# A change to a kernel

A Trainium2 kernel in raw Bass. Each change is traced through the code before it is run; then its result is given, and at the end why.

## The inputs

From the reference program:

~~~python
kernel_name = 'mk_xattn_ffn_d2_seqx_r8_52f7ee'
~~~

The reference program's inputs, by name, type and shape:

~~~text
x: float32 [8, 256, 128]
ctx_1024: float32 [8, 256, 128]
mask_Bx1xSxS2_ik1: int32 [8, 1, 256, 256]
L0_xattn_Wq: float32 [128, 128]
L0_xattn_bq: float32 [128]
L0_xattn_Wk: float32 [128, 128]
L0_xattn_bk: float32 [128]
L0_xattn_Wv: float32 [128, 128]
L0_xattn_bv: float32 [128]
L0_xattn_Wo: float32 [128, 128]
L0_xattn_bo: float32 [128]
L0_ffn_w1: float32 [512, 128]
L0_ffn_conv_w: float32 [512, 1, 3]
L0_ffn_conv_b: float32 [512]
L0_ffn_w2: float32 [128, 512]
L1_xattn_Wq: float32 [128, 128]
L1_xattn_bq: float32 [128]
L1_xattn_Wk: float32 [128, 128]
L1_xattn_bk: float32 [128]
L1_xattn_Wv: float32 [128, 128]
L1_xattn_bv: float32 [128]
L1_xattn_Wo: float32 [128, 128]
L1_xattn_bo: float32 [128]
L1_ffn_router_w: float32 [8, 128]
L1_ffn_fc1_w: float32 [8, 512, 128]
L1_ffn_fc2_w: float32 [8, 128, 512]
~~~

## The kernel

This version passes the check below. Parts that the changes do not touch are left out, as marked.

~~~python
import numpy as np
import concourse.bass as bass
from concourse import mybir
from contextlib import ExitStack
# ... lines 5 to 10 stand in the diff
ACT = mybir.ActivationFunctionType
AX = mybir.AxisListType
P = 128
DMA = 16
LN_EPS = 1e-5
QUANT_EPS = 1e-5
ROUND = 1.5 * 2.0 ** 23
MASK_A, MASK_B = 625.0 * 512.0, 3125.0
assert MASK_A * MASK_B == 1e9
STEPS = {
    "pv": (5, 5),
    "router": (None, 1),
    "ctx": (1, 1),
    "max1": (0, 2),
    "qk": (3, 3),
    "v": (7, 5),
    "mask": (None, 8),
    "max0": (11, 11),
    "x": (10, 15),
    "outT": (2, 3),
    "normT": (5, 7),
    "y": (8, 8),
    "a_log": (None, 0),
    "a_ctx": (2, 1),
    "a_max1": (0, 1),
    "a_out1": (0, 0),
    "a_qk": (3, 3),
    "a_v": (8, 6),
    "a_norm": (6, 7),
    "a_out0": (9, 9),
    "a_mask": (None, 7),
    "a_max0": (11, 11),
    "a_x": (9, 15),
    "d_norm": (3, 3),
    "d_qk": (5, 4),
    "d_res": (9, 9),
    "d_ln": (11, 12),
# ... lines 48 to 50 left out
def build(nc, inp, out):
    NB, S, D = inp["mask"].shape[1], inp["mask"].shape[4], inp["x"].shape[2]
    NT = S // P
# ... lines 54 to 77 left out
    with ExitStack() as ctx:
# ... lines 79 to 91 left out
        BANKS_HEAD = (0, 2)
# ... lines 93 to 102 left out
        minus_half = sb("minus_half", [P, NB * NT])
# ... lines 104 to 157 left out
        e_base = sb("e_base", [P, E])
        r_log = [sb(f"r_log{r}", [P, NT, E]) for r in range(2)]
        r_top = sb("r_top", [P, NT, 8])
        r_idx = sb("r_idx", [P, NT, 8], U32)
        r_gap = sb("r_gap", [P, NT])
        r_pick = sb("r_pick", [P, 2, NT, E])
        r_member = [sb(f"r_member{r}", [P, NT, E], BF16) for r in range(2)]
        r_before = [sb(f"r_before{r}", [P, NT + 1, E], BF16) for r in range(2)]
        r_rank = sb("r_rank", [P, NT + 1, E])
        r_place = sb("r_place", [P, NT, E])
        r_chosen = sb("r_chosen", [P, 2, NT, E])
        r_slot = sb("r_slot", [P, 2, NT], U32)
        NR = E + TILES
        t_num = sb("t_num", [1, NR], I32)
        t_iota = sb("t_iota", [1, NR])
        t_limit = sb("t_limit", [1, 2, NTT])
        t_upto = sb("t_upto", [1, E, E])
        t_cmp = sb("t_cmp", [1, E, NTT])
        t_sums = sb("t_sums", [1, E, E])
        t_count = sb("t_count", [1, 2, E])
        t_end = sb("t_end", [1, 2, E])
        t_done = sb("t_done", [1, 3, E])
        t_move = sb("t_move", [1, E])
        t_shift = sb("t_shift", [1, E])
        t_step = sb("t_step", [1, E])
        t_first = sb("t_first", [1, LATE])
        t_past = sb("t_past", [1, LATE, E - 1])
        t_prod = sb("t_prod", [1, LATE, E - 1])
        t_red = sb("t_red", [1, 2, LATE])
        t_tab = [sb(f"t_tab{w}", [1, 2, LATE], I32) for w in range(2)]
        x_ring = sb("x_ring", [P, RING, ROW])
        m_xT = sb("m_xT", [P, 2, P])
        m_w = sb("m_w", [P, WR, EH])
        m_h = sb("m_h", [P, 2, EC, P])
        y_back = k_blocks[0][:, :, :, :].rearrange("p s j k -> p (s j k)").bitcast(F32).rearrange(
            "p (g k f) -> p g k f", g=NG, k=2)
# ... lines 194 to 199 stand in the diff
        fa_last = sb("fa_last", [P, NT])
        xn_all = probs[:, 0, :, :, :].rearrange("p j k q -> p (j k q)").rearrange("p (n d) -> p n d", d=D)
        q_dram = [nc.dram_tensor(f"q_dram{r}", (H, HR, S), F32).ap() for r in range(2)]
        k_dram = [nc.dram_tensor(f"k_dram{r}", (H, 3 * DH, S), F32).ap() for r in range(2)]
        slots_dram = nc.dram_tensor("slots_dram", (SLOTS, ROW), F32).ap()
        y_dram = nc.dram_tensor("y_dram", (2 * NTOK, D), F32).ap()
        held = sem("held")
        x_loaded = [sem(f"x_loaded{part}") for part in range(3)]
        ctx_loaded = [sem("ctx_loaded0"), sem("ctx_loaded1")]
        wqk_loaded, wvo_loaded, w1_loaded = sem("wqk_loaded"), sem("wvo_loaded"), sem("w1_loaded")
        bias_loaded, bo_loaded = sem("bias_loaded"), sem("bo_loaded")
        ffn_loaded, conv_loaded = sem("ffn_loaded"), sem("conv_loaded")
        minus_loaded = [sem("minus_loaded0"), sem("minus_loaded1")]
        experts_loaded = sem("experts_loaded")
        x_rest = sem("x_rest")
        v_ready = sem("v_ready")
        zero_stored = sem("zero_stored")
        out_stored = sem("out_stored")
        const_ready = sem("const_ready")
        cast_ready = sem("cast_ready")
        stack_zeroed = [sem("stack_zeroed0"), sem("stack_zeroed1")]
        bias_ready, bo_sum = sem("bias_ready"), sem("bo_sum")
        x_biased = sem("x_biased")
        wq_scaled = sem("wq_scaled")
        f_stat, f_tern = sem("f_stat"), sem("f_tern")
        consts = sem("consts")
        class Ln:
            def __init__(self, n):
                self.st = sem(n + "_ln_stats")
                self.rstd = sem(n + "_ln_rstd")
                self.xn = sem(n + "_ln_xn")
                if n in ("a0", "f0"):
                    self.q = sem(n + "_ln_quant")
                self.xT = sem(n + "_ln_xT")
                if n != "a1":
                    self.xs = sem(n + "_ln_xT_sb")
        class Att:
            def __init__(self, n):
                s = lambda x: sem(n + "_" + x)
                self.qk_ps, self.qk_hi, self.qk_lo = s("qk_ps"), s("qk_hi"), s("qk_lo")
                self.to_dram = s("to_dram")
                self.stack = [s("stack_half0"), s("stack_half1")]
                self.v_ps, self.v_sb = s("v_ps"), s("v_sb")
                self.s_ps, self.s_max = s("s_ps"), s("s_max")
# ... lines 244 to 258 left out
                self.r_gap, self.r_half, self.r_w = s("router_gap"), s("router_tanh"), s("router_weight")
# ... lines 260 to 263 left out
        ln_pre, ln_a0, ln_f0, ln_a1 = Ln("pre"), Ln("a0"), Ln("f0"), Ln("a1")
        att = [Att("a0"), Att("a1")]
        fa_kept = sem("fa_kept")
        h_ps, h_act = sem("h_ps"), sem("h_act")
        h_mid, h_conv = sem("h_mid"), sem("h_conv")
        g_ps, g_stat, g_round, g_int = sem("g_ps"), sem("g_stat"), sem("g_round"), sem("g_int")
# ... lines 270 to 282 left out
        def bodies(eng, body, part, between={}):
# ... lines 284 to 299 left out
        def misc_bank(l, b):
            if l == 1 and isinstance(b, int) and b < 0:
                return BANKS_HEAD[b + 2]
# ... lines 303 to 319 left out
        def pre_apply(eng, part, applied):
            for n in PRE_TILES[part]:
                last = eng.tensor_scalar(xn_all[:, n, :], x_res[:, n, :], ln_mv[:, n, 0:1], ln_rstd[:, n:n + 1],
                                         ALU.subtract, ALU.mult)
            last.then_inc(applied, 1)
        def ln_stats(eng, s, b, produced):
# ... lines 326 to 330 left out
            if s is ln_f0 and b > 0:
# ... lines 332 to 335 left out
        def ln_power(eng, s, b):
# ... lines 337 to 339 left out
            eng.tensor_tensor(ln_rstd[:, 0:NT], ln_ve[:, 0:NT], minus_half[:, 0:NT], ALU.pow).then_inc(s.rstd, 1)
        def ln_apply(eng, s, b, add_bias=None):
            eng.wait_ge(s.rstd, b * 2 + 2)
            eng.wait_ge(s.xT, b)
            for i in range(NT):
                last = eng.tensor_scalar(xn[:, i, :], x_tile(b, i), ln_mv[:, i, 0:1], ln_rstd[:, i:i + 1],
                                         ALU.subtract, ALU.mult)
# ... lines 347 to 358 left out
        def quantise_rows(eng, s, b):
            hold(eng, s.q, b * 6 + 3)
            for i in range(NT):
                last = eng.tensor_scalar(xn[:, i, :], xn[:, i, :], qa[:, i, 2:3], ROUND, ALU.mult, ALU.add)
            last.then_inc(s.q, 1)
            hold(eng, s.q, b * 6 + 4)
            eng.tensor_scalar(xn[:, :, :], xn[:, :, :], ROUND + 127.0, ROUND - 128.0, ALU.min, ALU.max).then_inc(s.q, 1)
            hold(eng, s.q, b * 6 + 5)
            for i in range(NT):
                last = eng.tensor_scalar(xn[:, i, :], xn[:, i, :], ROUND, qa[:, i, 1:2], ALU.subtract, ALU.mult)
# ... lines 369 to 376 left out
            q_src = q_dram[r].rearrange("(s j) w q -> (j w) s q", j=HPS)
            eng.dma_start(q_stack[r][:, sets, :].bitcast(F32), q_src[:, sets, :]).then_inc(a.stack[half], DMA)
            for j in range(HPS):
                k_src = k_dram[r].rearrange("(s j) w q -> j w s q", j=HPS)[j]
                eng.dma_start(k_blocks[r][j * HR + DH:(j + 1) * HR, sets, j, :].bitcast(F32),
                              k_src[:, sets, :]).then_inc(a.stack[half], DMA)
        def parts_store(eng, a, r):
            eng.dma_start(q_dram[r][:, DH:HR, :].rearrange("h w q -> h (w q)"),
                          qk_parts[:, 0:3, :].bitcast(F32).rearrange("p t q -> p (t q)")).then_inc(a.to_dram, DMA)
            eng.dma_start(k_dram[r][:, :, :].rearrange("h w q -> h (w q)"),
                          qk_parts[:, 3:6, :].bitcast(F32).rearrange("p t q -> p (t q)")).then_inc(a.to_dram, DMA)
        def max_loads(eng, a, b, r, half):
            eng.wait_ge(a.mT_sb, b * 2 + half + 1)
            for part in range(2):
                eng.dma_start(q_stack[r][part:part + (HPS - 1) * HR + 1:HR, 2 * half:2 * half + 2, :].bitcast(F32),
                              maxT[part * HPS:(part + 1) * HPS, half, :, :]).then_inc(a.m_in[half], DMA)
        def mask_load(eng, a, b):
            eng.dma_start(mask_in[:, :, :, :], inp["mask"][:, b, :, :, :]).then_inc(a.k_in, DMA)
        def minus_load(eng, r):
            for j in range(HPS):
                rows_j = slice(j * HR, j * HR + 2)
                eng.dma_start(k_blocks[r][rows_j, :, j, :].bitcast(F32),
                              minus[rows_j, None, :].to_broadcast([2, SETS, S])).then_inc(minus_loaded[r], DMA)
        def in_packs(s):
            return len([j for j in range(TILES) if j // PACK % PACKS == s])
        def pack_landed(j):
            g = j // PACK
            return landed[g % PACKS], (g // PACKS * PACK + min(PACK, TILES - g * PACK)) * DMA
        def table_values(eng, part, row):
            n = (EARLY, LATE)[part]
            top = ((E - 1) * EW, SLOTS - P)[row]
            _, values = nc.values_load_multi_w_load_instructions(
                t_tab[part][0:1, row, 0:n], engines=[eng.engine], min_val=0, max_val=top,
                skip_runtime_bounds_check_because="sums of counts that add up to two for each token")
            return values
        def attention_sync(eng, l, part, between={}):
# ... lines 413 to 419 stand in the diff
                elif l == 1 and two_ahead(l, b) and after(b, -1):
                    eng.wait_ge(a.k_q, b + 2)
                    eng.wait_ge(a.k_k, b + 2)
                    mask_load(eng, a, b + 2)
                if exists(b + 1) and (l == 1 or after(b, -1)):
                    if exists(b - 1):
                        eng.wait_ge(a.t_ps, b * 16)
                    stack_loads(eng, a, b + 1, 1 - r, 1)
                if exists(b):
                    max_loads(eng, a, b, r, 1)
                if two_ahead(l, b):
                    eng.wait_ge(a.qk_lo, b + 3)
                    if after(b, -1):
                        for half in range(2):
                            eng.wait_ge(a.stack[half], (b + 1) * 5 * DMA)
                    else:
                        for half in range(2):
                            eng.wait_ge(att[0].stack[half], NB * 5 * DMA)
                    parts_store(eng, a, r)
                    hold(eng, a.to_dram, (b + 3) * 2 * DMA)
                    if exists(b):
# ... lines 441 to 446 stand in the diff
            bodies(eng, body, part, between)
        @block.sync
        def _(eng):
            def x_load(part):
                t = slice(part * NT, (part + 1) * NT if part < 2 else NB * NT)
                eng.dma_start(x_res[:, t, :], inp["x"][:, t, :]).then_inc(x_loaded[part], DMA)
            a = att[0]
            x_load(0)
            eng.dma_start(b_all[:, :], inp["b"]).then_inc(bias_loaded, DMA)
            x_load(1)
            eng.wait_ge(const_ready, 2)
            for r in range(2):
                eng.dma_start(q_dram[r][:, 0:DH, :], zeros[:, :]).then_inc(zero_stored, DMA)
            x_load(2)
            eng.dma_start(w_all[:, 2:4, :], inp["w"][:, 2:4, :]).then_inc(wvo_loaded, DMA)
            eng.wait_ge(const_ready, 3)
            eng.wait_ge(stack_zeroed[0], 2)
            minus_load(eng, 0)
            eng.dma_start(w_all[:, 4:8, :], inp["w"][:, 4:8, :]).then_inc(w1_loaded, DMA)
            eng.dma_start(bo_all[:, :, :].rearrange("p l d -> p (l d)"),
                          inp["bo"].partition_broadcast(P)).then_inc(bo_loaded, DMA)
            eng.dma_start(ffn_w[:, :, :], inp["ffn_w"]).then_inc(ffn_loaded, DMA)
            eng.wait_ge(a.qk_lo, 1)
            parts_store(eng, a, 0)
            eng.wait_ge(zero_stored, 2 * DMA)
            hold(eng, a.to_dram, 2 * DMA)
            for half in range(2):
                stack_loads(eng, a, 0, 0, half)
            eng.wait_ge(stack_zeroed[1], 2)
            minus_load(eng, 1)
            eng.wait_ge(a.qk_lo, 2)
            parts_store(eng, a, 1)
            eng.dma_start(ctxT[:, 2:NB, :], inp["ctxT"][:, 2:NB, :]).then_inc(ctx_loaded[1], DMA)
            hold(eng, a.to_dram, 4 * DMA)
            eng.wait_ge(a.stack[0], 5 * DMA)
            stack_loads(eng, a, 1, 1, 0)
            eng.dma_start(conv[:, :, :], inp["conv"]).then_inc(conv_loaded, DMA)
            eng.dma_start(conv_rows[:, :, :].rearrange("p k h -> p (k h)"),
# ... lines 485 to 490 stand in the diff
                              [P, SLOTS // P // RING, RING * ROW])).then_inc(zero_stored, DMA)
            eng.dma_start(experts[:, :], inp["experts"].rearrange("p e w f -> p (e w f)")).then_inc(experts_loaded, DMA)
            attention_sync(eng, 1, "head")
            attention_sync(eng, 1, "main 1")
            def rows_load(j, first):
                g = j // PACK
                if g >= PACKS and j % PACK == 0:
                    eng.wait_ge(y_out[g % PACKS], g // PACKS * PACK * DMA)
                eng.dma_start(x_ring[:, j % RING, :], slots_dram[bass.ds(first, P), :]).then_inc(landed[g % PACKS], DMA)
            a = att[1]
            eng.wait_ge(t_ready, 1)
            firsts = table_values(eng, 0, 1)
            eng.wait_ge(a.scattered, EARLY_B * 2 * NT * DMA)
            for j in range(EARLY):
                rows_load(j, firsts[j])
            eng.wait_ge(t_ready, 2)
            firsts = table_values(eng, 1, 1)
            eng.wait_ge(a.scattered, NB * 2 * NT * DMA)
            for j in range(EARLY, TILES):
                rows_load(j, firsts[j - EARLY])
            for s in range(PACKS):
                eng.wait_ge(y_out[s], in_packs(s) * DMA)
            y_src = y_dram.rearrange("(k p n) d -> p k (n d)", k=2, p=P)
            for g in range(NG):
                eng.dma_start(y_back[:, g, :, :], y_src[:, :, g * GT * D:(g + 1) * GT * D]).then_inc(landed[g], DMA)
            for g in range(NG):
                eng.wait_ge(y_added, 2 * g + 2)
                eng.dma_start(out[:, g * GT:(g + 1) * GT, :], x_res[:, g * GT:(g + 1) * GT, :]).then_inc(out_stored, DMA)
            eng.wait_ge(out_stored, NG * DMA)
        def route_members(eng, t, r):
            a = att[1]
            eng.wait_ge(a.r_top, 3 * t + 3)
            eng.tensor_tensor(r_gap[:, :], r_top[:, :, 0], r_top[:, :, 1], ALU.subtract).then_inc(a.r_gap, 1)
            if after(t, 0):
                eng.wait_ge(a.rank_ps, t)
            eng.tensor_tensor(r_member[r][:, :, :], r_pick[:, 0, :, :], r_pick[:, 1, :, :], ALU.add).then_inc(a.r_member, 1)
# ... lines 527 to 541 left out
        def route_weights(eng, t, r):
            a = att[1]
            eng.wait_ge(a.r_half, t + 1)
            for k in range(2):
                last = eng.tensor_scalar(rows[:, r, k, :, D + 1], r_gap[:, :], (0.5, -0.5)[k], 0.5, ALU.mult, ALU.add)
# ... lines 547 to 596 left out
        def attention_gpsimd(eng, l, part, between={}):
# ... lines 598 to 628 left out
            def max_parts(b, half):
# ... lines 630 to 636 left out
                eng.tensor_tensor(lo, src, hi.bitcast(F32), ALU.subtract).then_inc(a.m_split, 1)
            bodies(eng, body, part, between)
        @block.gpsimd
        def _(eng):
# ... lines 641 to 646 left out
            eng.memset(minus_half[:, :], -0.5).then_inc(const_ready, 1)
# ... lines 648 to 650 left out
            def pre_power(part):
# ... lines 652 to 655 left out
                eng.tensor_tensor(ln_rstd[:, t], ln_ve[:, t], minus_half[:, t], ALU.pow).then_inc(ln_pre.rstd, 1)
# ... lines 657 to 665 left out
            def ternary():
                eng.wait_ge(f_tern, 4)
                eng.wait_ge(conv_loaded, 3 * DMA)
                eng.tensor_scalar(ffn_w[:, :, :], ffn_w[:, :, :], ROUND, 1.0, ALU.subtract, ALU.min).then_inc(f_tern, 1)
# ... lines 670 to 706 left out
            for b in range(NB):
                ln_power(eng, ln_f0, b)
                ln_apply(eng, ln_f0, b, bo[1])
            attention_gpsimd(eng, 1, "main 1")
            moe_gpsimd(eng)
        def conv_middle(eng, b, r):
            eng.wait_ge(h_ps, b * 2 + 2)
            if after(b, 1):
                eng.wait_ge(h_act, 2 * (b - 1))
# ... lines 716 to 731 left out
        def ffn_silu(eng, b, r, half):
# ... lines 733 to 742 left out
            last.then_inc(h_act, 1)
        def pre_copy(eng, group, batches):
            eng.wait_ge(ln_pre.xT, group + 1)
            eng.activation(xnT_all[:, batches, :].rearrange("p b t -> p (b t)"),
                           ps[:, BANKS_PRE["x"][group], 0:(batches.stop - batches.start) * S], ACT.Copy).then_inc(ln_pre.xs, 1)
        def high_parts(eng, l, bank):
            for w, bias in enumerate((bq[l], bk[l])):
                last = eng.activation(qk_parts[:, 4 * w:4 * w + 2, :],
                                      ps[:, bank, None, w * S:(w + 1) * S].to_broadcast([P, 2, S]),
                                      ACT.Identity, bias=bias[:, 0:1])
            last.then_inc(att[l].qk_hi, 1)
# ... lines 754 to 780 left out
        def gap_tanh(eng, t):
            a = att[1]
            eng.wait_ge(a.r_gap, t + 1)
            eng.activation(r_gap[:, :], r_gap[:, :], ACT.Tanh, scale=0.5).then_inc(a.r_half, 1)
# ... lines 785 to 799 left out
        def attention_scalar(eng, l, part, between={}):
            a, at = att[l], AT[l]
            s = (ln_a0, ln_a1)[l]
            def body(b, r):
                for n in range(H):
                    if exists(b):
# ... lines 806 to 808 left out
                        eng.activation(probs[:, n // HPS % 2, n % HPS, :, :].rearrange("p k q -> p (k q)"),
                                       ps[:, head_bank(BANKS_T, n)[0], :], ACT.Exp).then_inc(a.p_sb, 1)
                    if l == 0 and n == at["a_x"] and exists(b - 2):
                        eng.wait_ge(s.xT, b - 1)
                        eng.activation(one(xnT_all, b - 2), ps[:, BANK_M, 0:S], ACT.Copy).then_inc(s.xs, 1)
# ... lines 814 to 831 left out
                    if n == at["a_qk"] and two_ahead(l, b):
                        eng.wait_ge(a.qk_ps, b + 3)
                        if after(b, -2):
                            eng.wait_ge(a.to_dram, (b + 2) * 2 * DMA)
# ... lines 836 to 876 left out
                               ACT.Silu).then_inc(m_act, 1)
            def y_copy(j):
                eng.wait_ge(m_y_ps, j + 1)
                eng.wait_ge(m_xT_ps, j + 1)
                eng.activation(x_ring[:, j % RING, 0:D], ps[:, BANK_Y[j % 2], 0:D], ACT.Copy,
                               scale=x_ring[:, j % RING, D + 1:D + 2]).then_inc(m_y_sb, 1)
            def step(j):
                if j + 2 < TILES:
                    token_copy(j + 2)
                if j + 1 < TILES:
                    silu(j + 1)
                y_copy(j)
            token_copy(0)
            eng.wait_ge(a.pv, NB * 4)
            eng.wait_ge(a.oT_ps, (NB - 1) * 2)
            eng.activation(o_raw[:, 1, :], ps[:, BANK_O[1], 0:S], ACT.Copy).then_inc(a.o_sb, 1)
            logits_copy(eng, NB - 2, 0)
            token_copy(1)
            silu(0)
            step(0)
            eng.wait_ge(a.nT_ps, NB)
            eng.activation(o_normT[:, :], ps[:, BANK_O[1], 0:S], ACT.Copy).then_inc(a.nT_sb, 1)
            gap_tanh(eng, NB - 2)
            step(1)
            rank_copy(eng, NB - 2)
            step(2)
            step(3)
            router_input(eng, NB - 1)
            step(4)
            logits_copy(eng, NB - 1, 1)
            step(5)
            step(6)
            gap_tanh(eng, NB - 1)
            rank_copy(eng, NB - 1)
            for j in range(7, TILES):
                step(j)
# ... lines 913 to 919 stand in the diff
            def int_copy(b):
                for i in range(NT):
                    eng.wait_ge(gi_ps, b * NT + NT)
                    eng.wait_ge(fy_ps, b)
                    eng.activation(f_intT[:, i, :, :].rearrange("p c t -> p (c t)"),
                                   ps[:, 6, i * 256:(i + 1) * 256].bitcast(BF16), ACT.Copy).then_inc(gi_sb, 1)
            def xT_copy(b):
                eng.wait_ge(ln_f0.xT, b + 1)
                eng.activation(one(xnT_all, b), ps[:, 6, 0:S], ACT.Copy).then_inc(ln_f0.xs, 1)
            def step(b, r):
                if exists(b + 1):
                    conv_middle(eng, b + 1, 1 - r)
                    ffn_silu(eng, b + 1, 1 - r, 0)
                if exists(b - 1):
                    int_copy(b - 1)
                if exists(b):
                    rounding(b)
                if exists(b + 1):
                    ffn_silu(eng, b + 1, 1 - r, 1)
                if exists(b - 2):
                    xT_copy(b - 2)
            a = att[1]
            ffn_steps(eng, step, {1: lambda: attention_scalar(eng, 0, "tail")})
            conv_middle(eng, NB - 2, 0)
            ffn_silu(eng, NB - 2, 0, 0)
            int_copy(NB - 4)
            rounding(NB - 3)
            ffn_silu(eng, NB - 2, 0, 1)
            eng.wait_ge(a.qk_ps, 1)
            high_parts(eng, 1, BANKS_HEAD[0])
            xT_copy(NB - 5)
            conv_middle(eng, NB - 1, 1)
            ffn_silu(eng, NB - 1, 1, 0)
            int_copy(NB - 3)
# ... lines 954 to 966 stand in the diff
            max_copy(eng, 1, 0, 0)
        @block.scalar
        def _(eng):
            eng.dma_start(w_all[:, 0:2, :], inp["w"][:, 0:2, :]).then_inc(wqk_loaded, DMA)
            eng.dma_start(ctxT[:, 0:2, :], inp["ctxT"][:, 0:2, :]).then_inc(ctx_loaded[0], DMA)
            def stack_zeros(half):
                eng.activation(k_blocks[1][:, 2 * half:2 * half + 2, :, :].rearrange("p s j q -> p (s j) q"),
                               zeros[:, None, :].to_broadcast([P, 2 * HPS, S]), ACT.Copy).then_inc(stack_zeroed[1], 1)
            a = att[0]
            eng.wait_ge(const_ready, 2)
            stack_zeros(0)
            eng.wait_ge(bias_loaded, DMA)
            eng.activation(b_all[:, 0:2], b_all[:, 0:2], ACT.Copy, scale=QSCALE).then_inc(bias_ready, 1)
            eng.wait_ge(wqk_loaded, DMA)
            eng.activation(wq[0], wq[0], ACT.Copy, scale=QSCALE).then_inc(wq_scaled, 1)
            pre_copy(eng, 0, slice(0, 1))
            eng.wait_ge(a.qk_ps, 1)
            eng.wait_ge(bias_ready, 1)
            high_parts(eng, 0, BANKS_PRE["qk"][0])
            pre_copy(eng, 1, slice(1, 2))
            stack_zeros(1)
            for l in range(2):
                eng.activation(bv_wide[:, l, :], zeros[:, 0:P], ACT.Identity, bias=bv[l][:, 0:1]).then_inc(bias_ready, 1)
            eng.wait_ge(a.qk_ps, 2)
            eng.wait_ge(a.to_dram, 2 * DMA)
            high_parts(eng, 0, BANKS_PRE["qk"][1])
            eng.wait_ge(w1_loaded, DMA)
            eng.activation(wq[1], wq[1], ACT.Copy, scale=QSCALE).then_inc(wq_scaled, 1)
            eng.wait_ge(f_tern, 2)
            for w in range(2):
                eng.activation(ffn_w[:, w, :], ffn_w[:, w, :], ACT.Copy, scale=wq_stat[:, 6 + w:7 + w],
                               bias=ROUND).then_inc(f_tern, 1)
            eng.wait_ge(v_ready, 4)
            attention_scalar(eng, 0, "main 0")
            ffn_scalar(eng)
            attention_scalar(eng, 1, "rest 1")
# ... lines 1003 to 1020 left out
        def residual_stats(eng, l, t):
# ... lines 1022 to 1025 left out
            else:
                eng.wait_ge(ln_f0.q, t + 1)
# ... lines 1028 to 1030 left out
        def masked_max(eng, t, n):
# ... lines 1032 to 1034 left out
            hold(eng, a.s_ps, t * 16 + n + 1)
# ... lines 1036 to 1041 left out
        def low_parts(eng, l, t, bank):
            a = att[l]
            eng.wait_ge(a.qk_hi, t + 1)
            for w, bias in enumerate((bq[l], bk[l])):
                last = eng.scalar_tensor_tensor(out=qk_parts[:, 2 + w, :], in0=ps[:, bank, w * S:(w + 1) * S],
                                                scalar=bias[:, 0:1], in1=qk_parts[:, 1 + 3 * w, :].bitcast(F32),
                                                op0=ALU.add, op1=ALU.subtract)
            last.then_inc(a.qk_lo, 1)
        def attention_vector(eng, l, part, between={}):
            a, at = att[l], AT[l]
            s = (ln_a0, ln_a1)[l]
            def body(b, r):
                for n in range(H):
                    if exists(b + 1):
                        if l == 0:
                            eng.wait_ge(a.s_ps, (b + 1) * 16 + n + 1)
# ... lines 1058 to 1066 left out
                    if n == at["d_qk"] and two_ahead(l, b):
                        low_parts(eng, l, b + 2, misc_bank(l, b))
# ... lines 1069 to 1082 left out
        def ln_rows(eng, t, r):
# ... lines 1084 to 1086 left out
            for i in range(NT):
                last = eng.tensor_scalar(rows[:, r, 0, i, 0:D], x_tile(t, i), ln_mv[:, i, 0:1], ln_rstd[:, i:i + 1],
                                         ALU.subtract, ALU.mult)
# ... lines 1090 to 1107 left out
        def tile_table(eng, part):
# ... lines 1109 to 1119 left out
            if part == 1:
                eng.tensor_tensor(t_count[:, 1, :], t_count[:, 1, :], t_done[:, 2, :], ALU.subtract).then_inc(t_op, 1)
# ... lines 1122 to 1152 left out
            eng.tensor_tensor(t_done[:, 1, :], t_end[:, 0, :], t_count[:, 0, :], ALU.subtract).then_inc(t_op, 1)
# ... lines 1154 to 1156 left out
            eng.tensor_tensor(t_done[:, 2, :], t_done[:, 0, :], t_done[:, 1, :], ALU.subtract).then_inc(t_op, 1)
            eng.wait_ge(t_op, 13)
            eng.tensor_tensor(t_move[:, 0:E - 1], t_done[:, 2, 1:E], t_done[:, 2, 0:E - 1], ALU.subtract).then_inc(t_op, 1)
# ... lines 1160 to 1182 left out
            weight_copy(7)
            router_top(eng, NB - 1, 1)
            weight_copy(8)
            weight_copy(9)
            tile_table(eng, 1)
            eng.wait_ge(t_ready, 2)
            weight_at += list(table_values(eng, 1, 0))
            for j in range(10, TILES):
                weight_copy(j)
            for g in range(NG):
                eng.wait_ge(landed[g], (in_packs(g) + 1) * DMA)
                part = x_res[:, g * GT:(g + 1) * GT, :].rearrange("p n d -> p (n d)")
                eng.tensor_tensor(part, part, y_back[:, g, 0, :], ALU.add).then_inc(y_added, 1)
                eng.wait_ge(y_added, 2 * g + 1)
                eng.tensor_tensor(part, part, y_back[:, g, 1, :], ALU.add).then_inc(y_added, 1)
        def ffn_vector(eng):
            def keep_factors(b):
                if after(b, 0):
                    eng.wait_ge(fx_new, b)
                eng.wait_ge(g_stat, b * 5 + 5)
                eng.tensor_copy(fa_last[:, :], fa[:, 2, :]).then_inc(fa_kept, 1)
            def quant_scale(b):
                for i in range(NT):
                    eng.wait_ge(g_ps, b * NT + i + 1)
                    last = eng.tensor_reduce(fa[:, 0, i:i + 1], ps[:, 4 + i, :], AX.X, ALU.max, apply_absolute_value=True)
                    last.then_inc(g_stat, 1)
                eng.wait_ge(g_stat, b * 5 + 2)
                if after(b, 0):
                    eng.wait_ge(g_round, b * NT)
                eng.tensor_scalar(fa[:, 3, :], fa[:, 0, :], QUANT_EPS, 1.0 / 127.0, ALU.max, ALU.mult).then_inc(g_stat, 1)
                eng.wait_ge(g_stat, b * 5 + 3)
                if after(b, 0):
                    eng.wait_ge(fa_kept, b)
                eng.reciprocal(fa[:, 1, :], fa[:, 3, :]).then_inc(g_stat, 1)
                eng.tensor_scalar(fa[:, 2, :], fa[:, 3, :], wq_stat[:, 3:4], None, ALU.mult).then_inc(g_stat, 1)
            def quant_clip(b):
# ... lines 1219 to 1229 stand in the diff
                for i in range(NT):
                    last = eng.scalar_tensor_tensor(out=x_tile(b, i), in0=ps[:, 7, i * P:(i + 1) * P],
                                                    scalar=fa_last[:, i:i + 1], in1=x_tile(b, i), op0=ALU.mult, op1=ALU.add)
                last.then_inc(fx_new, 1)
                ln_stats(eng, ln_f0, b, (fx_new, b + 1))
            def step(b, r):
                if exists(b - 1):
                    keep_factors(b - 1)
                quant_scale(b)
                if exists(b + 1):
                    conv_sides(eng, b + 1, 1 - r)
                quant_clip(b)
                if exists(b - 1):
                    residual(b - 1)
            ffn_steps(eng, step, {1: lambda: attention_vector(eng, 0, "tail")})
            step(NB - 3, 1)
            low_parts(eng, 1, 0, BANKS_HEAD[0])
# ... lines 1247 to 1252 stand in the diff
            masked_max(eng, 0, 1)
            masked_max(eng, 0, 2)
# ... lines 1255 to 1261 stand in the diff
        def _(eng):
            eng.memset(k_blocks[0][:, 0:2, :, :].bitcast(F32), 0.0).then_inc(stack_zeroed[0], 1)
            def pre_stats(part):
                tiles = range(part * NT, (part + 1) * NT if part < 2 else NB * NT)
                eng.wait_ge(x_loaded[part], DMA)
                for n in tiles:
                    last = eng.bn_stats(ln_st[:, n, :], x_res[:, n, :])
                last.then_inc(ln_pre.st, 1)
                eng.wait_ge(ln_pre.st, part * 2 + 1)
                for n in tiles:
                    last = eng.bn_aggr(ln_mv[:, n, :], ln_st[:, n, :])
                last.then_inc(ln_pre.st, 1)
            pre_stats(0)
            eng.wait_ge(ln_pre.rstd, 2)
            pre_apply(eng, 0, ln_pre.xn)
            pre_stats(1)
            for r in range(2):
                eng.memset(v_aug[r][:, :, :], 0.0).then_inc(v_ready, 1)
            eng.wait_ge(ln_pre.rstd, 4)
            pre_apply(eng, 1, ln_pre.xn)
            eng.wait_ge(v_ready, 2)
            for r in range(2):
                eng.memset(v_heads[r][:, :, :, DH:DA], 1.0).then_inc(v_ready, 1)
            low_parts(eng, 0, 0, BANKS_PRE["qk"][0])
            pre_stats(2)
            eng.wait_ge(const_ready, 4)
            eng.tensor_scalar(neg_mask_eye[:, :], ident[:, :], -MASK_A, None, ALU.mult).then_inc(cast_ready, 1)
            eng.tensor_copy(ident_bf[:, :], ident[:, :])
            eng.wait_ge(ffn_loaded, DMA)
            for w in range(2):
                eng.tensor_reduce(wq_stat[:, w:w + 1], ffn_w[:, w, :], AX.X, ALU.add,
                                  apply_absolute_value=True).then_inc(f_stat, 1)
            low_parts(eng, 0, 1, BANKS_PRE["qk"][1])
            eng.wait_ge(bo_sum, 2)
            eng.wait_ge(bo_loaded, DMA)
            for l in range(2):
# ... lines 1298 to 1310 left out
        def qk_products(eng, l, t, bank):
            eng.matmul(ps[:, bank, 0:S], wq[l][:, :], one(xnT_all, t), start=True, stop=True)
            eng.matmul(ps[:, bank, S:2 * S], wk[l][:, :], one(ctxT, t), start=True, stop=True).then_inc(att[l].qk_ps, 1)
# ... lines 1314 to 1328 left out
        def scores(eng, l, b, r, n):
# ... lines 1330 to 1341 left out
            mm.then_inc(a.s_ps, 1)
        def ffn_hidden(eng, b, r, half):
            if after(b, 1):
                eng.wait_ge(h_act, 2 * (b - 1))
# ... lines 1346 to 1357 left out
        def weighted_v(eng, l, b, r, st):
# ... lines 1359 to 1368 left out
            elif st == 2 and l == 1:
                eng.wait_ge(ln_f0.xs, NB)
# ... lines 1371 to 1378 left out
        def attention_tensor(eng, l, part, between={}):
            a, at = att[l], AT[l]
            s = (ln_a0, ln_a1)[l]
            src_ln = (ln_pre, ln_f0)[l]
            M = BANK_M
            def body(b, r):
                if l == 0 and isinstance(b, int) and b == 0:
                    eng.wait_ge(ln_pre.xs, 5)
# ... lines 1387 to 1399 left out
            def shifted(b, r, n):
# ... lines 1401 to 1403 left out
                if l == 1 and n == 0:
                    eng.wait_ge(a.k_k, b + 1)
                    if b == 0:
                        eng.wait_ge(h_act, 2 * NB)
# ... lines 1408 to 1418 left out
            def extras(b, r, n):
# ... lines 1420 to 1436 left out
                if n == at["qk"] and two_ahead(l, b):
# ... lines 1438 to 1441 left out
                    if l == 1:
                        eng.wait_ge(src_ln.xs, b + 3)
                    qk_products(eng, l, b + 2, M)
# ... lines 1445 to 1453 left out
                if l == 0 and n == at["x"] and exists(b - 2):
                    if exists(b + 1):
                        eng.wait_ge(a.v_sb, b + 2)
                    else:
                        eng.wait_ge(s.xs, b - 2)
                    xn_transposes(eng, s, b - 2, M, 0, (s.q, (b - 1) * 6))
                if n == at["max0"] and exists(b + 1):
                    if l == 1:
                        eng.wait_ge(a.v_sb, b + 2)
                    else:
                        eng.wait_ge(*((s.xs, b - 1) if exists(b - 2) else (a.v_sb, b + 2)))
# ... lines 1465 to 1561 left out
            tokens(0)
            router_logits(eng, NB - 2)
            eng.wait_ge(experts_loaded, DMA)
            up(0)
            tokens(1)
            out_transposes(eng, 1, NB - 1)
            step(0)
            norm_transposes(eng, 1, NB - 1)
            step(1)
            projection(eng, 1, NB - 1)
            eng.wait_ge(a.r_log, NB - 1)
            rank_sums(eng, NB - 2, 0)
            step(2)
            step(3)
            eng.wait_ge(a.rank_sb, NB - 1)
            row_transposes(eng, NB - 1, 1)
            step(4)
            router_logits(eng, NB - 1)
            step(5)
            step(6)
            eng.wait_ge(a.r_log, NB)
            rank_sums(eng, NB - 1, 1)
            for j in range(7, EARLY - 1):
                step(j)
            eng.wait_ge(t_ready, 2)
            weight_at += list(table_values(eng, 1, 0))
            for j in range(EARLY - 1, TILES):
                step(j)
        def ffn_tensor(eng):
            def act_transposes(b):
                eng.wait_ge(h_act, 2 * (b + 1))
                for i in range(NT):
                    eng.wait_ge(g_round, b * NT)
                    for c in range(FC):
                        mm = eng.transpose(ps[:, 4 + i, c * P:(c + 1) * P], f_act[:, c, i * P:(i + 1) * P], ident[:, :])
                    mm.then_inc(g_ps, 1)
            def int_transposes(b):
# ... lines 1599 to 1605 stand in the diff
                        mm = eng.transpose(bank[:, c * P:(c + 1) * P], f_int[:, i, c * P:(c + 1) * P], ident_bf[:, :])
                    mm.then_inc(gi_ps, 1)
            def output(b):
                eng.wait_ge(gi_sb, b * NT + NT)
                if b > 0:
                    eng.wait_ge(fx_new, b)
                for i in range(NT):
                    for c in range(FC):
                        mm = eng.matmul(ps[:, 7, i * P:(i + 1) * P], f_intT[:, i, c, :], w2[:, c, :],
                                        start=(c == 0), stop=(c == FC - 1))
                mm.then_inc(fy_ps, 1)
            def tokens(b):
                eng.wait_ge(gi_sb, min(b + 2, NB) * NT)
                if b > 0:
                    eng.wait_ge(ln_f0.xs, b)
                xn_transposes(eng, ln_f0, b, 6, 0, (ln_f0.xn, b + 1))
            def step(b, r):
                if exists(b - 1):
                    int_transposes(b - 1)
                if exists(b + 2):
                    ffn_hidden(eng, b + 2, r, 0)
                    ffn_hidden(eng, b + 2, r, 1)
                if exists(b - 1):
                    output(b - 1)
                if exists(b - 2):
                    tokens(b - 2)
                if exists(b + 1):
                    act_transposes(b + 1)
            eng.wait_ge(att[0].o_norm, NB * 2)
            act_transposes(0)
            ffn_hidden(eng, 1, 1, 1)
            a = att[1]
            ffn_steps(eng, step, {1: lambda: attention_tensor(eng, 0, "tail")})
            int_transposes(NB - 4)
            ffn_hidden(eng, NB - 1, 1, 0)
            ffn_hidden(eng, NB - 1, 1, 1)
            eng.wait_ge(h_act, 2 * (NB - 2) + 1)
            eng.wait_ge(wq_scaled, 2)
            eng.wait_ge(ln_f0.xs, 1)
            qk_products(eng, 1, 0, BANKS_HEAD[0])
            output(NB - 4)
            tokens(NB - 5)
            act_transposes(NB - 2)
            int_transposes(NB - 3)
# ... lines 1650 to 1655 stand in the diff
            output(NB - 2)
# ... lines 1657 to 1665 stand in the diff
            tokens(NB - 2)
            for n in range(5, 8):
                scores(eng, 1, 0, 0, n)
            eng.wait_ge(fx_new, NB)
            value_products(eng, 1, 0)
            scores(eng, 1, 0, 0, 8)
            tokens(NB - 1)
            for n in range(9, 12):
                scores(eng, 1, 0, 0, n)
            eng.wait_ge(a.v_sb, 1)
            max_transposes(eng, 1, 0, 0)
            for n in range(12, H):
                scores(eng, 1, 0, 0, n)
        @block.tensor
        def _(eng):
            a = att[0]
            eng.wait_ge(const_ready, 4)
            eng.wait_ge(ln_pre.xn, 1)
            pre_transposes(eng, 0, PRE_TILES[0])
            eng.wait_ge(wqk_loaded, DMA)
            eng.wait_ge(wq_scaled, 1)
            eng.wait_ge(ctx_loaded[0], DMA)
            eng.wait_ge(ln_pre.xs, 1)
            qk_products(eng, 0, 0, BANKS_PRE["qk"][0])
            eng.wait_ge(ln_pre.xn, 2)
            pre_transposes(eng, 1, PRE_TILES[1])
            eng.wait_ge(ln_pre.xs, 2)
            qk_products(eng, 0, 1, BANKS_PRE["qk"][1])
            eng.wait_ge(bias_ready, 3)
            eng.wait_ge(wvo_loaded, DMA)
            eng.wait_ge(w1_loaded, DMA)
            for l in range(2):
                eng.matmul(ps[:, BANKS_PRE["bo"], l * D:(l + 1) * D], bv_wide[:, l, :], wo[l][:, :],
                           start=True, stop=True).then_inc(bo_sum, 1)
            eng.wait_ge(const_ready, 6)
            eng.wait_ge(f_stat, 2)
            eng.matmul(ps[:, BANKS_PRE["mean"], 0:2], mean_ones[:, :], wq_stat[:, 0:2], start=True, stop=True).then_inc(f_stat, 1)
# ... lines 1703 to 1746 left out
~~~

## The check

Each version is built for the chip and then run in the instruction-level simulator with its race detector on. The run must end, and the outputs must be finite and agree with the reference within bounds. A version can fail by a data race, a semaphore race, a deadlock, NaN or inf, wrong values, a read of memory that it has not written, or a refusal by the build. The simulator fills memory that was never written with NaN and refuses most reads of bytes that still belong to an earlier tile. The race detector takes semaphore waits and drains, with what follows from them, as order. Queue order serves between TensorE's matmuls and transposes, except in the row-tile case below; on another engine it does not order a compute instruction's write after an earlier compute instruction's read, whatever the distance. It also counts as data races, when nothing orders them, two engines on one PSUM bank and 32-partition quadrant, reads included; two matmuls from different row tiles of one tiling mode into one bank and quadrant; and two Pool instructions in which different Q7 cores both read or both write the same 16 partitions, the cores being counted from each operand's start partition. A wait on an engine's compute instruction covers its earlier compute instructions. Most reads of SBUF or PSUM bytes last written under another tensor's name are refused, padding included.

## Change 1, to the kernel above

~~~diff
--- before.py
+++ after.py
@@ -5,6 +5,7 @@
 F32 = mybir.dt.float32
 F32R = mybir.dt.float32r
 BF16 = mybir.dt.bfloat16
+I16 = mybir.dt.int16
 I32 = mybir.dt.int32
 U32 = mybir.dt.uint32
 ALU = mybir.AluOpType
@@ -194,6 +195,7 @@
         f_act = probs[:, 0, 2:4, :, :].rearrange("p j k q -> p (j k q)").rearrange("p (c t) -> p c t", c=FC)
         f_round = probs[:, 1, 0:2, :, :].rearrange("p j k q -> p (j k q)").rearrange("p (i h) -> p i h", i=NT)
         conv_out = sb("conv_out", [P, 2, 2, S])
+        f_whole = f_round.bitcast(I16).rearrange("p i (h w) -> p i h w", w=2)[:, :, :, 0]
         f_int = sb("f_int", [P, NT, FF], BF16)
         f_intT = sb("f_intT", [P, NT, FC, P], BF16)
         fa = sb("fa", [P, 4, NT])
@@ -413,7 +415,6 @@
             a = att[l]
             def body(b, r):
                 if l == 1 and b == -2:
-                    mask_load(eng, a, 0)
                     eng.wait_ge(a.k_q, 1)
                     eng.wait_ge(a.k_k, 1)
                     mask_load(eng, a, 1)
@@ -441,6 +442,8 @@
                         eng.wait_ge(a.t_ps, b * 16 + 8)
                     else:
                         eng.wait_ge(att[0].t_ps, NB * 16)
+                        if b == -1:
+                            eng.wait_ge(a.s_ps, 1)
                     stack_loads(eng, a, b + 2, r, 0)
                 if exists(b + 1):
                     max_loads(eng, a, b + 1, 1 - r, 0)
@@ -485,6 +488,7 @@
                           inp["conv_rows"].partition_broadcast(P)).then_inc(conv_loaded, DMA)
             eng.dma_start(routerT[:, :], inp["router"]).then_inc(conv_loaded, DMA)
             attention_sync(eng, 0, "main 0")
+            mask_load(eng, att[1], 0)
             eng.wait_ge(consts, 1)
             eng.dma_start(slots_dram.rearrange("(p t r) w -> p t (r w)", p=P, r=RING),
                           x_ring[:, None, :, :].rearrange("p o r w -> p o (r w)").to_broadcast(
@@ -913,7 +917,7 @@
         def ffn_scalar(eng):
             def rounding(b):
                 eng.wait_ge(g_stat, b * 5 + 5)
-                eng.wait_ge(g_int, b * 2 * NT)
+                eng.wait_ge(g_int, b * NT)
                 for i in range(NT):
                     eng.activation(f_round[:, i, :], ps[:, 4 + i, :], ACT.Copy, scale=fa[:, 1, i:i + 1],
                                    bias=ROUND).then_inc(g_round, 1)
@@ -954,13 +958,14 @@
             rounding(NB - 2)
             ffn_silu(eng, NB - 1, 1, 1)
             xT_copy(NB - 4)
+            eng.activation(r_gap[:, :], minus_half[:, 0:NT], ACT.Exp)
+            eng.wait_ge(a.qk_ps, 2)
+            eng.wait_ge(a.to_dram, 2 * DMA)
+            high_parts(eng, 1, BANKS_HEAD[1])
             int_copy(NB - 2)
             rounding(NB - 1)
             xT_copy(NB - 3)
             int_copy(NB - 1)
-            eng.wait_ge(a.qk_ps, 2)
-            eng.wait_ge(a.to_dram, 2 * DMA)
-            high_parts(eng, 1, BANKS_HEAD[1])
             xT_copy(NB - 2)
             value_copy(eng, 1, 0)
             xT_copy(NB - 1)
@@ -1219,11 +1224,7 @@
                 for i in range(NT):
                     eng.wait_ge(g_round, b * NT + i + 1)
                     eng.wait_ge(gi_ps, b * NT)
-                    eng.tensor_scalar(f_round[:, i, :], f_round[:, i, :], ROUND, 127.0, ALU.subtract,
-                                      ALU.min).then_inc(g_int, 1)
-                for i in range(NT):
-                    eng.wait_ge(g_int, b * 2 * NT + i + 1)
-                    eng.tensor_scalar(f_int[:, i, :], f_round[:, i, :], -128.0, None, ALU.max).then_inc(g_int, 1)
+                    eng.tensor_scalar(f_int[:, i, :], f_whole[:, i, :], 127.0, -128.0, ALU.min, ALU.max).then_inc(g_int, 1)
             def residual(b):
                 eng.wait_ge(fy_ps, b + 1)
                 eng.wait_ge(fa_kept, b + 1)
@@ -1247,6 +1248,7 @@
             step(NB - 2, 0)
             keep_factors(NB - 2)
             quant_scale(NB - 1)
+            low_parts(eng, 1, 1, BANKS_HEAD[1])
             quant_clip(NB - 1)
             masked_max(eng, 0, 0)
             residual(NB - 2)
@@ -1255,7 +1257,6 @@
             keep_factors(NB - 1)
             masked_max(eng, 0, 3)
             residual(NB - 1)
-            low_parts(eng, 1, 1, BANKS_HEAD[1])
             for n in range(4, H):
                 masked_max(eng, 0, n)
         @block.vector
@@ -1599,7 +1600,7 @@
                 if b > 1:
                     eng.wait_ge(ln_f0.xs, b - 1)
                 for i in range(NT):
-                    eng.wait_ge(g_int, b * 2 * NT + NT + i + 1)
+                    eng.wait_ge(g_int, b * NT + i + 1)
                     eng.wait_ge(gi_sb, b * NT)
                     bank = ps[:, 6, i * 256:(i + 1) * 256].bitcast(BF16)
                     for c in range(FC):
@@ -1650,6 +1651,8 @@
             output(NB - 3)
             tokens(NB - 4)
             act_transposes(NB - 1)
+            eng.wait_ge(ln_f0.xs, 2)
+            qk_products(eng, 1, 1, BANKS_HEAD[1])
             int_transposes(NB - 2)
             scores(eng, 1, 0, 0, 0)
             scores(eng, 1, 0, 0, 1)
@@ -1657,9 +1660,6 @@
             tokens(NB - 3)
             scores(eng, 1, 0, 0, 2)
             int_transposes(NB - 1)
-            eng.wait_ge(h_act, 2 * (NB - 1) + 1)
-            eng.wait_ge(ln_f0.xs, 2)
-            qk_products(eng, 1, 1, BANKS_HEAD[1])
             scores(eng, 1, 0, 0, 3)
             output(NB - 1)
             scores(eng, 1, 0, 0, 4)
~~~

### Trace

1. The diff, hunk by hunk.
- The name `I16` is added.
- `f_whole` is added, an int16 view of `f_round` (inside `probs`) that keeps half-word 0 of each word.
- `mask_load(eng, a, 0)` leaves layer 1's body at b == -2. It now follows `attention_sync(eng, 0, "main 0")`, ahead of `wait_ge(consts, 1)`. It touches `mask_in` and `k_in`.
- Sync gains `wait_ge(a.s_ps, 1)` at b == -1, before batch 1's half-0 `stack_loads`.
- `rounding`, `quant_clip` and `int_transposes` count `g_int` by NT per batch instead of 2*NT. Two vector ops become one, reading `f_whole` and writing `f_int`.
- ScalarE gains an Exp from `minus_half` into `r_gap`, and `high_parts(eng, 1, BANKS_HEAD[1])` moves ahead of `int_copy(NB - 2)`.
- VectorE's `low_parts(eng, 1, 1, ...)` moves ahead of `quant_clip(NB - 1)`.
- TensorE's `qk_products(eng, 1, 1, ...)`, bank 2, moves to just after `act_transposes(NB - 1)`. Its `h_act` wait is removed.

2. Does the int16 view hold the right integer? ROUND = 12582912 is 0x4B400000 in fp32, where one ulp is 1. For integer v the word is 0x4B400000 + v, so the low half is v modulo 65536. v = 5 gives 0x0005, v = -3 gives 0xFFFD, and v = -127 gives 0xFF81. Factor `fa[:, 1]` is 127 over the row's absolute maximum (floored at QUANT_EPS), so |v| is about 127 at most, far inside int16. The old code needed every mantissa bit of `f_round` to survive its write, so the write is plain fp32. Min with 127 and max with -128 give the old integers, which bf16 holds exactly.

3. Shape and legality of that operand. `f_round` is [P, NT, FF] and contiguous. The bitcast gives [P, NT, 2*FF], the split gives [P, NT, FF, 2], and index 0 gives [P, NT, FF] with a step of 4 bytes. The start is 2-byte aligned, the tensor is in SBUF, and the name is still `probs`. The Trainium skill's VectorE page has integer operands converted to fp32, exact below 2^24. The view is legal.

4. `g_int` counts. `quant_clip(b)` now adds NT.
- Trip b=0: `rounding(0)` waits for 0, the clip raises it to NT, and `int_transposes(0)` waits for i+1.
- Trip b=1: `rounding(1)` waits for NT, meaning batch 0's `f_round` reads are done. Transposes wait for NT+i+1.
- Last: `rounding(NB-1)` waits for (NB-1)*NT, and transposes for (NB-1)*NT+i+1, at most NB*NT, exactly the total.

The one remaining write of `f_int` sits behind `eng.wait_ge(gi_ps, b * NT)`, so batch b-1's transposes have read it. No other `g_int` wait is printed.

5. Layer 1's later Exp into `probs` against the clip's last read: VectorE issues `quant_clip(NB - 1)` before the `masked_max` calls whose maxima the main loop's probabilities need. A wait on that engine's later result covers the clip. The exact Exp waits are in omitted lines, but the change does not reorder those two.

6. Bank 2 for the earlier `qk_products`. The removed wait was `h_act >= 2 * (NB - 1) + 1`. `act_transposes(NB - 1)`, directly ahead on TensorE, waits for `h_act >= 2 * NB`, which is stronger and also covers the second SiLU half. `wait_ge(ln_f0.xs, 2)` moves along, and `wq_scaled` was awaited before batch 0's product.

7. Could scores 0 to 2 now meet the QK result in bank 2? In the passing order they preceded the bank-2 product with no printed wait for their maxima in between, and score 3 followed with no printed wait for `low_parts`. A bank shared with them would have collided there. The bank list is not printed, but that arrangement points away from bank 2. `high_parts` waits for `qk_ps` 2 and `low_parts` for `qk_hi` 2, so the two readers of bank 2 are serial.

8. `qk_parts` reuse. `high_parts(eng, 1, ...)` still follows `wait_ge(a.to_dram, 2 * DMA)`, so batch 0's two stores have landed. Batch 1's stores need `qk_lo` 2, which comes after that wait, so they cannot fill the count.

9. Does the earlier group form a cycle? TensorE at the product needs `h_act` 2*NB (`ffn_silu(NB-1, 1, 1)`), `g_round` (NB-1)*NT (`rounding(NB-2)`) and `xs` 2, all issued by ScalarE before its `high_parts`. Its `tokens(NB-4)` needs `xs` NB-4, from `xT_copy(NB-5)`, and Pool's normalisation of batch NB-4, fed by `step(NB-3)`. ScalarE needs `to_dram` 2*DMA. Sync stores batch 0 after `qk_lo` 1, which VectorE gives after `step(NB-3)`. Sync also needs `k_q` and `k_k` 1, whose producers are omitted. No printed FFN stream holds them, and Pool's printed tail is the ln_f0 loop followed by main 1. Production after that whole loop would already have blocked scores 0, so it lies earlier. VectorE then runs `quant_scale(NB-1)`, `low_parts` and `quant_clip(NB-1)`. The clip needs `gi_ps` (NB-1)*NT from `int_transposes(NB-2)`, which TensorE issues after the product. That transpose needs `xs` NB-3, from `xT_copy(NB-4)`, ahead of `high_parts`. The chain runs forward.

10. Why the added `s_ps` wait, and can it block? Batch 0 and batch 1 both add 5*DMA to `stack[0]`. Formerly `qk_lo` 2 came after `masked_max(eng, 0, 3)`, so score 0 had consumed its wait before batch 1's loads were issued. Now `qk_lo` 2 can come before any score, and batch 1's increments could meet batch 0's wait. `eng.wait_ge(a.s_ps, 1)` restores the order. Score 0 needs half 0 of batch 0, loaded at b == -2. Half 1 is issued earlier in the b == -1 body than the new wait. `max_loads` for batch 0 comes later, but `max_transposes` comes after scores 0 to 11, so score 0 does not need it. No cycle appears.

11. Do the earlier stack loads overwrite anything live? `q_stack[1]` and `k_blocks[1]` are last read by layer 0, covered by `att[0].t_ps` at NB*16. `q_dram[1]` is covered by `att[0].stack` at NB*5*DMA. The printed FFN views alias `probs` only.

12. Warm-up Exp. `minus_half` is written by Pool before its `ln_pre` powers. ScalarE has waited for `ln_pre.xT`, which chains back through VectorE to `ln_pre.rstd`, covering that memset. `r_gap` is next written after `r_top`, which depends on logits that ScalarE copies later in its queue, and that wait covers the Exp. `gap_tanh` reads `r_gap` only after `a.r_gap`. The value exp(-0.5) is finite and discarded.

13. Early mask load. The printed loads of `mask_in` belong to layer 1 alone, and the old one had no wait of its own. The move drops only order after `consts`, whose next use is the DMA that spreads `x_ring`. The definition of `mask_in` and the increments of `consts` are omitted. Batch 1's load still follows `k_q` and `k_k` 1, so `k_in` stays unambiguous.

14. Weighing. No printed line shows a fault. The riskiest new access is batch 1's stack load, closed by `eng.wait_ge(a.s_ps, 1)`. The bank-2 product is closed by the `h_act` wait in `act_transposes(NB - 1)`. What remains is a hidden dependence of `mask_in` on `consts`, or an unseen `g_int` wait. The forecast is a pass.

Verdict before the run: it passes the check (chance of passing: 84 in 100).

### Result

The version passed the check. It also gave the right result on a Trainium2 chip.

## Why change 1 passed

A near version failed with a semaphore race:

~~~text
SemaphoreRace: SP (I-305) increments semaphore 183:a1_stack_half0 from 80 to 96 and is not ordered after PE (I-7353)'s wait for it >= 80, which can be met by SP (I-288) (incremented it to 32), SP (I-289) (incremented it to 48), SP (I-290) (incremented it to 64), SP (I-291) (incremented it to 80) and also by SP (I-289) (incremented it to 48), SP (I-290) (incremented it to 64), SP (I-291) (incremented it to 80) and this update: on hardware the wait may pass after either.
~~~

From that version to this one:

~~~diff
--- before.py
+++ after.py
@@ -443,4 +443,6 @@
                     else:
                         eng.wait_ge(att[0].t_ps, NB * 16)
+                        if b == -1:
+                            eng.wait_ge(a.s_ps, 1)
                     stack_loads(eng, a, b + 2, r, 0)
                 if exists(b + 1):
~~~

The fragile place is `stack[0]` of layer 1. Batch 0's half-0 loads raise it from 0 to 5*16 = 80, and score 0 needs 80; that wait stands in left-out lines. Batch 1's loads raise the same semaphore further.

In the kernel before the change, `low_parts(eng, 1, 1, BANKS_HEAD[1])` came after `masked_max(eng, 0, 3)`. Since `masked_max` holds for `a.s_ps`, `qk_lo` 2 implied that score 0 had run, and sync stores and loads batch 1 only after `eng.wait_ge(a.qk_lo, b + 3)`, which is 2 at b == -1. The change moves `low_parts` ahead of every `masked_max`, and the product it reads ahead of every score, so that cover is gone. `eng.wait_ge(a.s_ps, 1)` puts it back: score 0's completion proves PE's wait passed before sync issues batch 1's loads.

The near version lacks only this line and the `if b == -1:` above it. Its message has SP (I-305) raising `a1_stack_half0` from 80 to 96, unordered after PE (I-7353)'s wait for 80; 96 is the first load of batch 1, and PE (I-7353) is likely score 0's wait. The rule behind the message: an increment that a wait did not count must be ordered after that wait, or after the increments that the wait counted. The Trainium skill's DMA page gives the hardware reason: engine completions of a later DMA sharing the semaphore can fill the count before the earlier one has landed.

The trace in hindsight. The forecast was right. Step 10 decided it: it found that `qk_lo` 2 can now precede any score, named the shared count of 5*DMA on `stack[0]`, and closed it with `eng.wait_ge(a.s_ps, 1)`. It also showed the wait cannot block, since `max_transposes` follows scores 0 to 11. Step 7 rested on an inference about an unprinted bank list, step 9 on unprinted producers of `k_q` and `k_k`, step 12 on unprinted router waits, and step 13 on the unprinted definition of `mask_in` and the increments of `consts`. The pass settles these doubts for the checker; the chip run gave the right result.

To carry over. When a producer is moved ahead of a consumer on the same engine, list what its semaphore used to imply downstream: a later batch's DMA increments to a shared semaphore need proof that the earlier batch's wait on it has already passed, or that the increments which that wait counts have all been made.
